# A change to a kernel

A Trainium2 kernel in Tile for eight cores. Each change is traced through the code before it is run; then its result is given, and at the end why.

## The inputs

From the reference program:

~~~python
kernel_name = 'mk_flamingo_gated_d1_seqx_r4_5b48bb'
~~~

The reference program's inputs, by name, type and shape, before any split over the cores:

~~~text
x: bfloat16 [4, 512, 512]
fside_BxS2xS2_0: bfloat16 [4, 512, 512]
ctx_1024: bfloat16 [4, 512, 256]
g_xattn: bfloat16 [1]
g_ffn: bfloat16 [1]
L0_ffn_gate_weight: bfloat16 [32, 512]
L0_ffn_gate_up_proj: bfloat16 [32, 384, 512]
L0_ffn_down_proj: bfloat16 [32, 512, 192]
~~~

## The kernel

This version passes the check below.

~~~python
from concourse import bass, mybir
from concourse.masks import make_identity
F32 = mybir.dt.float32
BF = mybir.dt.bfloat16
F16 = mybir.dt.float16
F32R = mybir.dt.float32r
ALU = mybir.AluOpType
AF = mybir.ActivationFunctionType
AX = mybir.AxisListType
EPS_Q = 1e-6
EPS_LN = 1e-5
QMAX = 127.0
MAGIC = 1536.0
CAP = 48
J = CAP // 16
NE = 32
EL = 4
def input_shard_spec():
    ab = ("core_a", "core_b")
    return {
        "x": (ab, "hbm", None),
        "fside_BxS2xS2_0": (ab, None, None),
        "ctx_1024": (ab, None, None),
        "L0_ffn_gate_up_proj": (("core_a", "core_b", "hbm"), None, None),
        "L0_ffn_down_proj": (("core_a", "core_b", "hbm"), None, None),
    }
def kernel(tc, ins, outs):
    nc = tc.nc
    with (
        nc.allow_low_precision(reason="bf16 matmul operands"),
        tc.sbuf_pool(name="sb", bufs=1) as sb,
        tc.sbuf_pool(name="sw", bufs=2) as sw,
        tc.psum_pool(name="pp", bufs=6) as pp,
        tc.psum_pool(name="pa", bufs=1) as pa,
    ):
        ET = mybir.EngineType
        with tc.manual_schedule(engines={ET.PE, ET.Activation, ET.DVE, ET.Pool}):
            emit(tc, nc, ins, outs, sb, sw, pp, pa)
def emit(tc, nc, ins, outs, sb, sw, pp, pa):
    V, S, G, T = nc.vector, nc.scalar, nc.gpsimd, nc.tensor
    def ps(shape, dt):
        return pp.tile(shape, dt, tag="mm", name="mm")
    fill_no = [0]
    def pf(shape, dt):
        fill_no[0] += 1
        return pa.tile(shape, dt, tag=f"acc{fill_no[0] % 2}", name="fill")
    ax_own = sb.tile([128, 4], F32, name="ax_own")
    ax_all = sb.tile([128, 8, 4], F32, name="ax_all")
    aa_own = sb.tile([128, 2], F32, name="aa_own")
    aa_all = sb.tile([128, 8, 2], F32, name="aa_all")
    snd = sb.tile([128, 2, 8, 8 * CAP], BF, name="snd")
    rcv = sb.tile([128, 2, 8, 8 * CAP], BF, name="rcv")
    ysnd = snd[:].rearrange("p h o f -> p (h o f)").rearrange("p (e j f) -> p e j f", e=EL, j=J)
    yrcv = sb.tile([128, EL, J, 512], BF, name="yrcv")
    x3 = sb.tile([128, 2, 512], BF, name="x3")
    xall = sb.tile([128, 2, 8, 512], BF, name="xall")
    x_sb = sb.tile([128, 2, 512], BF, name="x_sb")
    w_sb = sb.tile([128, 4, 512], BF, name="w_sb")
    dw_sb = sb.tile([128, 4, 256], BF, name="dw_sb")
    gw_sb = sb.tile([32, 512], BF, name="gw_sb")
    gx = sb.tile([128, 2], BF, name="gx")
    gup = sb.tile([128, EL, 3, 512], BF, name="gup")
    dwn = sb.tile([128, EL, 4, 192], BF, name="dwn")
    xd = ins["x"].rearrange("b t d -> (b t) d").rearrange("(t p) d -> t p d", p=128)
    wd_ = ins["fside_BxS2xS2_0"].rearrange("b t d -> (b t) d").rearrange("(r p) d -> p r d", p=128)
    cd = ins["ctx_1024"].rearrange("b t d -> (b t) d").rearrange("(r p) d -> p r d", p=128)
    nc.sync.dma_start(out=x_sb[:, 0], in_=xd[0])
    nc.scalar.dma_start(out=x_sb[:, 1], in_=xd[1])
    nc.sync.dma_start(out=w_sb[:], in_=wd_)
    nc.sync.dma_start(out=dw_sb[:], in_=cd)
    nc.sync.dma_start(out=gw_sb[:], in_=ins["L0_ffn_gate_weight"][:, :])
    gud = ins["L0_ffn_gate_up_proj"]
    for e in range(EL):
        nc.sync.dma_start(out=gup[:, e, 0], in_=gud[e, 0:128, :])
        nc.sync.dma_start(out=gup[:, e, 1], in_=gud[e, 192:320, :])
        nc.sync.dma_start(out=gup[0:64, e, 2], in_=gud[e, 128:192, :])
        nc.sync.dma_start(out=gup[64:128, e, 2], in_=gud[e, 320:384, :])
        nc.sync.dma_start(out=dwn[:, e], in_=ins["L0_ffn_down_proj"][e].rearrange("(m p) d -> p m d", p=128))
    nc.sync.dma_start(out=gx[:, 0:1], in_=ins["g_xattn"][None, :].to_broadcast([128, 1]))
    nc.sync.dma_start(out=gx[:, 1:2], in_=ins["g_ffn"][None, :].to_broadcast([128, 1]))
    idf = sb.tile([128, 128], F32, name="idf")
    idb = sb.tile([128, 128], BF, name="idb")
    idh = sb.tile([128, 128], F16, name="idh")
    dum = sb.tile([128, 4], F32, name="dum")
    mhalf = sb.tile([128, 4], F32, name="mhalf")
    half = sb.tile([128, 4], F32, name="half")
    V.memset(dum[:], 0.0)
    S.activation(dum[:, 1:2], dum[:, 0:1], AF.Silu)
    make_identity(nc, idf[:])
    V.memset(mhalf[:], -0.5)
    V.memset(half[:], 0.5)
    V.tensor_copy(idb[:], idf[:])
    V.tensor_copy(idh[:], idf[:])
    pid = nc.vector.partition_id()
    pb = nc.vector.snap((pid // 2) * 2)
    tri = sb.tile([128, 128], BF, name="tri")
    G.memset(tri[:], 0.0)
    G.affine_select(out=tri[:], in_=tri[:], compare_op=ALU.is_ge, fill=1.0, base=0, pattern=[[-1, 128]], channel_multiplier=1)
    onesb = sb.tile([128, 128], BF, name="onesb")
    G.memset(onesb[:], 1.0)
    onesf = sb.tile([128, 128], F32, name="onesf")
    G.memset(onesf[:], -1.0 / 512.0)
    iota = sb.tile([128, CAP, 8], BF, name="iota")
    G.iota(iota[:], pattern=[[1, CAP], [0, 8]], base=1, channel_multiplier=0, allow_small_or_imprecise_dtypes=True)
    lgb = sb.tile([128, 2, 41], F32, name="lgb")
    G.memset(lgb[:], -1e30)
    rst = sb.tile([128, 2, 41], F32, name="rst")
    G.memset(rst[:], 1.0)
    G.memset(rst[:, :, 32:33], 0.0)
    wgT = sb.tile([128, EL, 4, 384], BF, name="wgT")
    wdT = sb.tile([128, EL, 2, 512], BF, name="wdT")
    def unit_g(e, m):
        pt = pf([128, 4, 128], BF)
        for c in range(4):
            T.transpose(pt[:, c, :], gup[:, e, m, c * 128:(c + 1) * 128], idb[:])
        S.copy(wgT[:, e, :, m * 128:(m + 1) * 128], pt[:])
    def unit_d(e, hh):
        n = 128 if hh == 0 else 64
        pt = pf([n, 4, 128], BF)
        for m in range(4):
            T.transpose(pt[:, m, :], dwn[:, e, m, hh * 128:hh * 128 + n], idb[:])
        S.copy(wdT[0:n, e, hh, :], pt[:].rearrange("p a b -> p (a b)"))
    units = [(unit_g, e, m) for e in range(EL) for m in range(3)] + [(unit_d, e, hh) for e in range(EL) for hh in range(2)]
    def fill(n):
        for _ in range(n):
            if units:
                f, e, m = units.pop(0)
                f(e, m)
    def ln_tiles(nm):
        st = sb.tile([128, 2, 6], F32, name=nm + "st")
        mv = sb.tile([128, 2, 2], F32, name=nm + "mv")
        ve = sb.tile([128, 2], F32, name=nm + "ve")
        rstd = sb.tile([128, 2], F32, name=nm + "rstd")
        return st, mv, ve, rstd
    st1, mv, ve1, rstd = ln_tiles("l1")
    for t in range(2):
        V.bn_stats(st1[:, t, :], x_sb[:, t, :])
        V.bn_aggr(mv[:, t, :], st1[:, t, :])
    V.tensor_scalar(ve1[:], mv[:, :, 1], EPS_LN, None, ALU.add)
    G.tensor_tensor(rstd[:], ve1[:], mhalf[:, 0:2], ALU.pow)
    absw = sb.tile([128, 4, 512], BF, name="absw")
    absd = sb.tile([128, 4, 256], BF, name="absd")
    for r in range(2):
        S.activation(absw[:, 2 * r:2 * r + 2], w_sb[:, 2 * r:2 * r + 2], AF.Abs)
    S.activation(absd[:], dw_sb[:], AF.Abs)
    xnb = sb.tile([128, 2, 512], BF, name="xnb")
    for t in range(2):
        V.tensor_scalar(xnb[:, t, :], x_sb[:, t, :], mv[:, t, 0:1], rstd[:, t:t + 1], ALU.subtract, ALU.mult)
    pT = ps([128, 4, 256], BF)
    for t in range(2):
        for c in range(4):
            T.transpose(pT[:, c, t * 128:(t + 1) * 128], xnb[:, t, c * 128:(c + 1) * 128], idb[:])
    V.tensor_reduce(ax_own[:], pT[:], AX.X, ALU.max, apply_absolute_value=True)
    G8 = [list(range(8))]
    with tc.collective(
        replica_groups=G8,
        shared_outs=[ax_all[:], aa_all[:], rcv[:], yrcv[:], xall[:]],
        sems=10,
    ) as cc:
        sem = cc.sems
        def gather(own, alls, sm):
            inc = cc.remote_dma_broadcast_einops(alls[:], own[:], remote_sem=sm, repeat="R p f -> S p R f")
            cc.wait_inc(sm, inc, acquire=[alls[:]])
        def smooth(alls, rw, n, nm, mid):
            z = sb.tile([128, n], F32, name=nm + "z")
            s = sb.tile([128, n], F32, name=nm + "s")
            rs = sb.tile([128, n], F32, name=nm + "rs")
            V.scalar_tensor_tensor(z[:].unsqueeze(1), alls[:, bass.ds(pb, 1), :], EPS_Q, alls[:, bass.ds(pb + 1, 1), :], ALU.max, ALU.max)
            V.tensor_tensor(z[:], z[:], rw[:], ALU.mult)
            G.tensor_tensor(s[:], z[:], half[:, 0:n], ALU.pow)
            mid()
            V.tensor_scalar(s[:], s[:], EPS_Q, None, ALU.max)
            V.reciprocal(rs[:], s[:])
            return s, rs
        def bcast(dst, s, n):
            for c in range(n):
                T.matmul(dst[:, c * 128:(c + 1) * 128], s[:, c:c + 1].to_broadcast([128, 128]).bitcast(F32R), idf[:].bitcast(F32R),
                         start=True, stop=True)
        def colmax(absv, n, nm):
            c1 = sb.tile([128, 2, n * 128], BF, name=nm + "c1")
            c2 = sb.tile([128, n * 128], BF, name=nm + "c2")
            am = sb.tile([128, n], F32, name=nm + "am")
            rw = sb.tile([128, n], F32, name=nm + "rw")
            V.tensor_tensor(c1[:], absv[:, 0:2], absv[:, 2:4], ALU.max)
            V.tensor_tensor(c2[:], c1[:, 0], c1[:, 1], ALU.max)
            pW = ps([128, n, 128], BF)
            for c in range(n):
                T.transpose(pW[:, c, :], c2[:, c * 128:(c + 1) * 128], idb[:])
            V.tensor_reduce(am[:], pW[:], AX.X, ALU.max)
            V.tensor_scalar(am[:], am[:], EPS_Q, None, ALU.max)
            V.reciprocal(rw[:], am[:])
            return rw
        gather(ax_own, ax_all, sem[0])
        raw = colmax(absw[:], 4, "w")
        gwT = sb.tile([128, 4, 32], F32, name="gwT")
        pg = pf([128, 4, 32], BF)
        for c in range(4):
            T.transpose(pg[:, c, :], gw_sb[:, c * 128:(c + 1) * 128], idb[0:32, 0:32])
        S.copy(gwT[:], pg[:])
        pgs = pf([128, 32], F32)
        for c in range(4):
            T.matmul(pgs[:], onesf[:], gwT[:, c, :], start=c == 0, stop=c == 3)
        gws = sb.tile([128, 32], F32, name="gws")
        S.copy(gws[:], pgs[:])
        fill(3)
        rad = [None]
        def mid1():
            rad[0] = colmax(absd[:], 2, "d")
        s1, rs1 = smooth(ax_all, raw, 4, "s1", mid1)
        pS = ps([128, 512], F32)
        pR = ps([128, 512], F32)
        bcast(pS, s1, 4)
        bcast(pR, rs1, 4)
        Ssb = sb.tile([128, 512], F32, name="Ssb")
        S.copy(Ssb[:], pS[:])
        def row_scale(am, n, nm):
            sc = sb.tile([128, n], F32, name=nm + "sc")
            iv = sb.tile([128, n], F32, name=nm + "iv")
            V.tensor_scalar(sc[:], am, EPS_Q, 1.0 / QMAX, ALU.max, ALU.mult)
            V.reciprocal(iv[:], sc[:])
            return sc, iv
        xdT = sb.tile([128, 4, 256], BF, name="xdT")
        xs = sb.tile([128, 2, 512], F32, name="xs")
        xam = sb.tile([128, 2], F32, name="xam")
        xq = sb.tile([128, 2, 512], F16, name="xq")
        xdq = sb.tile([128, 2, 512], BF, name="xdq")
        ws = sb.tile([128, 4, 512], F32, name="ws")
        wam = sb.tile([128, 4], F32, name="wam")
        wsc = sb.tile([128, 4], F32, name="wsc")
        wiv = sb.tile([128, 4], F32, name="wiv")
        wqT = sb.tile([128, 4, 512], BF, name="wqT")
        def wmax(r):
            V.tensor_reduce(wam[:, r:r + 1], ws[:, r, :], AX.X, ALU.max, apply_absolute_value=True)
        def wrow(r):
            V.tensor_scalar(wsc[:, r:r + 1], wam[:, r:r + 1], EPS_Q, 1.0 / QMAX, ALU.max, ALU.mult)
            V.reciprocal(wiv[:, r:r + 1], wsc[:, r:r + 1])
        def wquant(r):
            q = sw.tile([128, 512], F16, name="wq")
            S.activation(q[:], ws[:, r, :], AF.Identity, bias=MAGIC, scale=wiv[:, r:r + 1])
            pt = ps([128, 4, 128], F16)
            for c in range(4):
                T.transpose(pt[:, c, :], q[:, c * 128:(c + 1) * 128], idh[:])
            return pt
        def wev(r, pt, eng):
            if eng == 0:
                V.tensor_scalar(wqT[:, :, r * 128:(r + 1) * 128], pt[:], -MAGIC, None, ALU.add)
            else:
                S.activation(wqT[:, :, r * 128:(r + 1) * 128], pt[:], AF.Identity, bias=-MAGIC)
        G.tensor_tensor(ws[:, 0, :], w_sb[:, 0, :], Ssb[:], ALU.mult)
        G.tensor_tensor(ws[:, 1, :], w_sb[:, 1, :], Ssb[:], ALU.mult)
        V.tensor_tensor(ws[:, 2, :], w_sb[:, 2, :], pS[:], ALU.mult)
        wmax(2)
        fill(2)
        for t in range(2):
            V.scalar_tensor_tensor(xs[:, t, :], x_sb[:, t, :], mv[:, t, 0:1], pR[:], ALU.subtract, ALU.mult)
            if t == 0:
                wrow(2)
                p2 = wquant(2)
            V.tensor_reduce(xam[:, t:t + 1], xs[:, t, :], AX.X, ALU.max, apply_absolute_value=True)
        wev(2, p2, 1)
        fill(1)
        wmax(0)
        V.tensor_tensor(xam[:], xam[:], rstd[:], ALU.mult)
        wrow(0)
        xsc, xiv = row_scale(xam[:], 2, "x")
        V.tensor_tensor(xiv[:], xiv[:], rstd[:], ALU.mult)
        p0 = wquant(0)
        V.tensor_tensor(ws[:, 3, :], w_sb[:, 3, :], pS[:], ALU.mult)
        for t in range(2):
            S.activation(xq[:, t, :], xs[:, t, :], AF.Identity, bias=MAGIC, scale=xiv[:, t:t + 1])
        wmax(3)
        px = []
        for t in range(2):
            V.tensor_scalar(xdq[:, t, :], xq[:, t, :], -MAGIC, xsc[:, t:t + 1], ALU.add, ALU.mult)
            pt = ps([128, 4, 128], BF)
            for c in range(4):
                T.transpose(pt[:, c, :], xdq[:, t, c * 128:(c + 1) * 128], idb[:])
            px.append(pt)
        wrow(3)
        wmax(1)
        wrow(1)
        p3 = wquant(3)
        wev(0, p0, 0)
        S.copy(xdT[:, :, 0:128], px[0][:])
        S.copy(xdT[:, :, 128:256], px[1][:])
        p1 = wquant(1)
        wev(3, p3, 1)
        wev(1, p1, 0)
        aT = sb.tile([128, 2, 256], F32, name="aT")
        for i in range(2):
            pG = ps([128, 256], F32)
            pU = ps([128, 256], F32)
            for (pp_, r) in (((pU, 2), (pG, 0)) if i == 0 else ((pU, 3), (pG, 1))):
                for k in range(4):
                    T.matmul(pp_[:], wqT[:, k, r * 128:(r + 1) * 128], xdT[:, k, :], start=k == 0, stop=k == 3)
            sg = sw.tile([128, 256], F32, name="sg")
            S.activation(sg[:], pG[:], AF.Silu, scale=wsc[:, i:i + 1])
            V.scalar_tensor_tensor(aT[:, i, :], pU[:], wsc[:, 2 + i:3 + i], sg[:], ALU.mult, ALU.mult)
            V.tensor_reduce(aa_own[:, i:i + 1], aT[:, i, :], AX.X, ALU.max, apply_absolute_value=True)
        gather(aa_own, aa_all, sem[1])
        G.tensor_tensor(gwT[:], gwT[:], gws[:].unsqueeze(1).to_broadcast([128, 4, 32]), ALU.add)
        tg = sb.tile([128, 2], F32, name="tg")
        S.activation(tg[:], gx[:], AF.Tanh)
        fill(5)
        s2, rs2 = smooth(aa_all, rad[0], 2, "s2", lambda: None)
        gwh = sb.tile([128, 4, 32], BF, name="gwh")
        gwl = sb.tile([128, 4, 32], BF, name="gwl")
        pS2 = ps([128, 256], F32)
        bcast(pS2, s2, 2)
        asT = sb.tile([128, 2, 256], F32, name="asT")
        for i in range(2):
            S.activation(asT[:, i, :], aT[:, i, :], AF.Copy, scale=rs2[:, i:i + 1])
        pA = ps([128, 2, 256], F32)
        for i in range(2):
            for t in range(2):
                T.transpose(pA[:, t, i * 128:(i + 1) * 128], asT[:, i, t * 128:(t + 1) * 128], idf[:])
        fill(1)
        dqT = sb.tile([128, 2, 512], BF, name="dqT")
        dss = sb.tile([128, 4, 256], F32, name="dss")
        dam = sb.tile([128, 4], F32, name="dam")
        dsc = sb.tile([128, 4], F32, name="dsc")
        div_ = sb.tile([128, 4], F32, name="div")
        ddq = sb.tile([128, 4, 256], BF, name="ddq")
        aam = sb.tile([128, 2], F32, name="aam")
        dq16 = sb.tile([128, 4, 256], F16, name="dq16")
        for hh in range(2):
            rr = slice(2 * hh, 2 * hh + 2)
            V.tensor_tensor(dss[:, rr], dw_sb[:, rr], pS2[:].unsqueeze(1).to_broadcast([128, 2, 256]), ALU.mult)
            V.tensor_reduce(dam[:, rr], dss[:, rr], AX.X, ALU.max, apply_absolute_value=True)
            V.tensor_scalar(dsc[:, rr], dam[:, rr], EPS_Q, 1.0 / QMAX, ALU.max, ALU.mult)
            V.reciprocal(div_[:, rr], dsc[:, rr])
            for r in (2 * hh, 2 * hh + 1):
                S.activation(dq16[:, r], dss[:, r], AF.Identity, bias=MAGIC, scale=div_[:, r:r + 1])
        G.tensor_copy(gwh[:], gwT[:])
        G.tensor_tensor(gwl[:], gwT[:], gwh[:], ALU.subtract)
        V.tensor_reduce(aam[:], pA[:], AX.X, ALU.max, apply_absolute_value=True)
        asc, aiv = row_scale(aam[:], 2, "a")
        aq = sb.tile([128, 2, 256], F16, name="aq")
        aqT = sb.tile([128, 2, 256], BF, name="aqT")
        pD = [ps([128, 2, 256], BF) for _ in range(2)]
        for r in range(4):
            V.tensor_scalar(ddq[:, r], dq16[:, r], -MAGIC, dsc[:, r:r + 1], ALU.add, ALU.mult)
            for c in range(2):
                T.transpose(pD[r // 2][:, c, (r % 2) * 128:(r % 2 + 1) * 128], ddq[:, r, c * 128:(c + 1) * 128], idb[:])
            if r == 1:
                S.copy(dqT[:, :, 0:256], pD[0][:])
        V.tensor_scalar(asc[:], asc[:], tg[:, 0:1], None, ALU.mult)
        for t in range(2):
            S.activation(aq[:, t, :], pA[:, t, :], AF.Identity, bias=MAGIC, scale=aiv[:, t:t + 1])
            pt = ps([128, 2, 128], F16)
            for c in range(2):
                T.transpose(pt[:, c, :], aq[:, t, c * 128:(c + 1) * 128], idh[:])
            V.tensor_scalar(aqT[:, :, t * 128:(t + 1) * 128], pt[:], -MAGIC, None, ALU.add)
        S.copy(dqT[:, :, 256:512], pD[1][:])
        S.activation(dum[:, 2:4], aq[:, :, 0], AF.Exp, scale=0.0)
        x2 = sb.tile([128, 2, 512], F32, name="x2")
        pOs = []
        for t in range(2):
            pO = ps([128, 512], F32)
            for k in range(2):
                T.matmul(pO[:], aqT[:, k, t * 128:(t + 1) * 128], dqT[:, k, :], start=k == 0, stop=k == 1)
            V.scalar_tensor_tensor(x2[:, t, :], pO[:], asc[:, t:t + 1], x_sb[:, t, :], ALU.mult, ALU.add)
        xh = sb.tile([128, 4, 256], BF, name="xh")
        xl = sb.tile([128, 4, 256], BF, name="xl")
        st2, mv2, ve2, rstd2 = ln_tiles("l2")
        pL = ps([128, 2, 32], F32)
        ptx = []
        for t in range(2):
            pt = ps([128, 4, 128], F32)
            for c in range(4):
                T.transpose(pt[:, c, :], x2[:, t, c * 128:(c + 1) * 128], idf[:])
            S.copy(xh[:, :, t * 128:(t + 1) * 128], pt[:])
            ptx.append(pt)
        for t in range(2):
            tt = slice(t * 128, (t + 1) * 128)
            V.bn_stats(st2[:, t, :], x2[:, t, :])
            V.bn_aggr(mv2[:, t, :], st2[:, t, :])
            if t == 1:
                V.tensor_scalar(ve2[:], mv2[:, :, 1], EPS_LN, None, ALU.add)
                G.tensor_tensor(rstd2[:], ve2[:], mhalf[:, 0:2], ALU.pow)
            V.tensor_tensor(xl[:, :, tt], ptx[t][:], xh[:, :, tt], ALU.subtract)
            for k in range(4):
                T.matmul(pL[:, t, :], xh[:, k, tt], gwh[:, k, :], start=k == 0, stop=False)
                T.matmul(pL[:, t, :], xh[:, k, tt], gwl[:, k, :], start=False, stop=False)
            for k in range(4):
                T.matmul(pL[:, t, :], xl[:, k, tt], gwh[:, k, :], start=False, stop=k == 3)
        x2n = sb.tile([128, 2, 512], BF, name="x2n")
        nmx = sb.tile([128, 2], F32, name="nmx")
        ex = sb.tile([128, 2, 41], F32, name="ex")
        V.tensor_copy(lgb[:, :, 0:32], pL[:])
        for t in range(2):
            V.max(lgb[:, t, 33:41], lgb[:, t, 0:32])
        V.scalar_tensor_tensor(nmx[:], lgb[:, :, 33], -1.0, rstd2[:], ALU.mult, ALU.mult)
        for t in range(2):
            S.activation(ex[:, t, :], lgb[:, t, :], AF.Exp, bias=nmx[:, t:t + 1], scale=rstd2[:, t:t + 1])
        S.activation(dum[:, 0:2], ex[:, :, 32], AF.Silu)
        for t in range(2):
            V.tensor_scalar(x2n[:, t, :], x2[:, t, :], mv2[:, t, 0:1], rstd2[:, t:t + 1], ALU.subtract, ALU.mult)
        fill(20)
        cuma = sb.tile([128, 2, 41], F32, name="cuma")
        fl = lambda ap: ap.rearrange("p t f -> p (t f)")
        V.tensor_tensor_scan(fl(cuma[:]), fl(rst[:]), fl(ex[:]), 0.0, ALU.mult, ALU.add)
        cum = cuma[:, :, 32:41]
        thr = sb.tile([128, 2], F32, name="thr")
        V.tensor_scalar(thr[:], cum[:, :, 8], 1e-12, 0.8, ALU.max, ALU.mult)
        kp = sb.tile([128, 2, 8], F32, name="kp")
        rep = sb.tile([128, 2, 32], F32, name="rep")
        cmb = sb.tile([128, 2, 32], F32, name="cmb")
        for t in range(2):
            V.scalar_tensor_tensor(kp[:, t, :], cum[:, t, 0:8], thr[:, t:t + 1], ex[:, t, 33:41], ALU.is_lt, ALU.mult)
        for t in range(2):
            V.match_replace(rep[:, t, :], kp[:, t, :], ex[:, t, 0:32], 0.0)
        msk = sb.tile([128, 2, 32], BF, name="msk")
        V.tensor_tensor(msk[:], ex[:, :, 0:32], rep[:], ALU.not_equal)
        pP = ps([128, 2, 32], F32)
        T.matmul(pP[:, 0, :], tri[:], msk[:, 0, :], start=True, stop=True)
        T.matmul(pP[:, 1, :], onesb[:], msk[:, 0, :], start=True, stop=False)
        T.matmul(pP[:, 1, :], tri[:], msk[:, 1, :], start=False, stop=True)
        G.tensor_tensor(cmb[:], ex[:, :, 0:32], rep[:], ALU.subtract)
        sk = sb.tile([128, 2], F32, name="sk")
        V.tensor_reduce(sk[:], kp[:], AX.X, ALU.add)
        vs = sb.tile([128, 2, EL, 8], BF, name="vs")
        for t in range(2):
            V.scalar_tensor_tensor(vs[:, t], pP[:, t, :].rearrange("p (o e) -> p e o", e=EL), 1.0,
                                   msk[:, t, :].rearrange("p (o e) -> p e o", e=EL), ALU.add, ALU.mult)
        P = sb.tile([128, 2, EL, CAP, 8], BF, name="P")
        PW = sb.tile([128, 2, EL, J, 128], BF, name="PW")
        wgt = sb.tile([128, 2, 32], F32, name="wgt")
        wv = wgt[:].rearrange("p t (o e) -> p t e o", e=EL)
        CT = sb.tile([128, EL, J, 2, 128], BF, name="CT")
        def onehot(e):
            for t in range(2):
                V.tensor_tensor(P[:, t, e], iota[:], vs[:, t, e].unsqueeze(1).to_broadcast([128, CAP, 8]), ALU.is_equal)
        def weigh(e):
            for t in range(2):
                G.tensor_tensor(PW[:, t, e].rearrange("p j (o s) -> p j s o", o=8), P[:, t, e].rearrange("p (j s) o -> p j s o", j=J),
                                wv[:, t, e].unsqueeze(1).unsqueeze(1).to_broadcast([128, J, 16, 8]), ALU.mult)
        sv = snd[:].rearrange("p h o (e c s) -> p h e c s o", e=2, c=4)
        rv = rcv[:].rearrange("p h o (e c s) -> p h e c o s", e=2, c=4)
        inc3 = [None]
        def dispatch(e):
            for c in range(4):
                pt = ps([128, CAP, 8], F32)
                for t in range(2):
                    T.matmul(pt[:], x2n[:, t, c * 128:(c + 1) * 128], P[:, t, e], start=t == 0, stop=t == 1)
                if c % 2 == 1:
                    V.tensor_copy(sv[:, e // 2, e % 2, c], pt[:])
                else:
                    S.copy(sv[:, e // 2, e % 2, c], pt[:])
        def send(h):
            inc3[0] = cc.remote_dma_broadcast_einops(rcv[:, h], snd[:, h], remote_sem=sem[2 + h], rearrange="R p S f -> S p R f")
        onehot(0)
        onehot(1)
        dispatch(0)
        V.tensor_scalar(sk[:], sk[:], 1e-12, None, ALU.max)
        V.reciprocal(sk[:], sk[:])
        V.tensor_scalar(sk[:], sk[:], tg[:, 1:2], None, ALU.mult)
        for t in range(2):
            G.tensor_scalar(wgt[:, t, :], cmb[:, t, :], sk[:, t:t + 1], None, ALU.mult)
        weigh(0)
        onehot(2)
        dispatch(1)
        send(0)
        weigh(1)
        onehot(3)
        dispatch(2)
        dispatch(3)
        weigh(2)
        send(1)
        cc.wait_inc(sem[2], inc3[0], acquire=[rcv[:, 0]])
        weigh(3)
        cc.wait_inc(sem[3], inc3[0], acquire=[rcv[:, 1]])
        acc = []
        pgu = {}
        def gmm(e, i):
            pt = ps([128, 8, CAP], F32)
            for c in range(4):
                T.matmul(pt[:], wgT[:, e, c, i * 128:(i + 1) * 128], rv[:, e // 2, e % 2, c], start=c == 0, stop=c == 3)
            pgu[e, i] = pt
        hs = {}
        jv = lambda ap: ap.rearrange("p r (j s) -> p r j s", j=J)
        def hidden(e, part):
            if part == 0:
                s_a = sw.tile([128, 8, CAP], BF, name="sa")
                h1 = sw.tile([128, J, 128], BF, name="h1")
                S.activation(s_a[:], pgu[e, 0][:], AF.Silu)
                V.tensor_tensor(h1[:].rearrange("p j (r s) -> p r j s", r=8), jv(s_a[:]), jv(pgu[e, 1][:]), ALU.mult)
                hs[e, 0] = h1
            else:
                s_c = sw.tile([64, 8, CAP], BF, name="scx")
                h2 = sw.tile([64, J, 128], BF, name="h2")
                S.activation(s_c[:], pgu[e, 2][0:64], AF.Silu)
                V.tensor_tensor(h2[:].rearrange("p j (r s) -> p r j s", r=8), jv(s_c[:]), jv(pgu[e, 2][64:128]), ALU.mult)
                hs[e, 1] = h2
        inc4 = [None]
        def down(e):
            for j in range(J):
                py = ps([128, 512], F32)
                T.matmul(py[:], hs[e, 0][:, j, :], wdT[:, e, 0, :], start=True, stop=False)
                T.matmul(py[:], hs[e, 1][:, j, :], wdT[0:64, e, 1, :], start=False, stop=True)
                if j % 2 == 0:
                    V.tensor_copy(ysnd[:, e, j, :], py[:])
                else:
                    S.copy(ysnd[:, e, j, :], py[:])
            inc4[0] = cc.remote_dma_broadcast_einops(yrcv[:, e], ysnd[:, e], remote_sem=sem[4 + e],
                                                     rearrange="R (S p) j f -> S (R p) j f", sizes={"p": 16})
        def ctrans(e):
            for j in range(J):
                pt = ps([128, 2, 128], BF)
                for t in range(2):
                    T.transpose(pt[:, t, :], PW[:, t, e, j, :], idb[:])
                if j % 2 == 0:
                    V.tensor_copy(CT[:, e, j], pt[:])
                else:
                    S.copy(CT[:, e, j], pt[:])
        def combine(e):
            cc.wait_inc(sem[4 + e], inc4[0], acquire=[yrcv[:, e]])
            if not acc:
                for t in range(2):
                    acc.append(pa.tile([128, 512], F32, tag=f"acc{t}", name=f"acc{t}"))
            for t in range(2):
                for j in range(J):
                    T.matmul(acc[t][:], CT[:, e, j, t, :], yrcv[:, e, j, :],
                             start=e == 0 and j == 0, stop=e == EL - 1 and j == J - 1)
        ctrans(0)
        for i in range(3):
            gmm(0, i)
        hidden(0, 0)
        hidden(0, 1)
        for e in range(EL):
            if e + 1 < EL:
                gmm(e + 1, 0)
                ctrans(e + 1)
            else:
                combine(0)
                combine(1)
            down(e)
            if e + 1 < EL:
                gmm(e + 1, 1)
                gmm(e + 1, 2)
                hidden(e + 1, 0)
                hidden(e + 1, 1)
        combine(2)
        combine(3)
        out = outs[0].rearrange("b t d -> (b t) d").rearrange("(r t p) d -> t p r d", t=2, p=128)
        for t in range(2):
            V.tensor_tensor(x3[:, t, :], acc[t][:], x2[:, t, :], ALU.add)
            inc5 = cc.remote_dma_broadcast_einops(xall[:, t], x3[:, t, :], remote_sem=sem[8 + t], repeat="R p f -> S p R f")
        for t in range(2):
            cc.wait_inc(sem[8 + t], inc5, acquire=[xall[:, t]])
        for t in range(2):
            nc.sync.dma_start(out=out[t], in_=xall[:, t])
~~~

## The check

Each version is built for the chip and then run in the instruction-level simulator with its race detector on. The run must end, and the outputs must be finite and agree with the reference within bounds. A version can fail by a data race, a semaphore race, a deadlock, NaN or inf, wrong values, a read of memory that it has not written, or a refusal by the build. The simulator fills memory that was never written with NaN and refuses most reads of bytes that still belong to an earlier tile. Tile gives a tile its slot at its first write; tiles of one tag take their slots in the order in which the code first writes them, while other ready work may be reordered; a deadlock over slots is found when the kernel is built.

## Change 1, to the kernel above

~~~diff
--- before.py
+++ after.py
@@ -120,6 +120,10 @@
         for m in range(4):
             T.transpose(pt[:, m, :], dwn[:, e, m, hh * 128:hh * 128 + n], idb[:])
         S.copy(wdT[0:n, e, hh, :], pt[:].rearrange("p a b -> p (a b)"))
+    h2s = [sb.tile([128, J, 128], BF, name=f"h2s{i}") for i in range(2)]
+    for i in range(2):
+        G.memset(h2s[i][:], 0.0)
+    G.memset(wdT[64:128, :, 1, :], 0.0)
     units = [(unit_g, e, m) for e in range(EL) for m in range(3)] + [(unit_d, e, hh) for e in range(EL) for hh in range(2)]
     def fill(n):
         for _ in range(n):
@@ -150,6 +154,10 @@
     for t in range(2):
         for c in range(4):
             T.transpose(pT[:, c, t * 128:(t + 1) * 128], xnb[:, t, c * 128:(c + 1) * 128], idb[:])
+    wc = sb.tile([128, 3, 512], BF, name="wc")
+    dc = sb.tile([128, 3, 256], BF, name="dc")
+    for i in range(2):
+        V.tensor_tensor(wc[:, i], absw[:, 2 * i], absw[:, 2 * i + 1], ALU.max)
     V.tensor_reduce(ax_own[:], pT[:], AX.X, ALU.max, apply_absolute_value=True)
     G8 = [list(range(8))]
     with tc.collective(
@@ -163,56 +171,56 @@
             cc.wait_inc(sm, inc, acquire=[alls[:]])
         def smooth(alls, rw, n, nm, mid):
             z = sb.tile([128, n], F32, name=nm + "z")
-            s = sb.tile([128, n], F32, name=nm + "s")
-            rs = sb.tile([128, n], F32, name=nm + "rs")
+            s = sb.tile([128, 2 * n], F32, name=nm + "s")
+            sh = sb.tile([128, 2 * n], BF, name=nm + "sh")
+            sl = sb.tile([128, 2 * n], BF, name=nm + "sl")
             V.scalar_tensor_tensor(z[:].unsqueeze(1), alls[:, bass.ds(pb, 1), :], EPS_Q, alls[:, bass.ds(pb + 1, 1), :], ALU.max, ALU.max)
             V.tensor_tensor(z[:], z[:], rw[:], ALU.mult)
-            G.tensor_tensor(s[:], z[:], half[:, 0:n], ALU.pow)
+            G.tensor_tensor(s[:, 0:n], z[:], half[:, 0:n], ALU.pow)
             mid()
-            V.tensor_scalar(s[:], s[:], EPS_Q, None, ALU.max)
-            V.reciprocal(rs[:], s[:])
-            return s, rs
-        def bcast(dst, s, n):
+            V.tensor_scalar(s[:, 0:n], s[:, 0:n], EPS_Q, None, ALU.max)
+            V.reciprocal(s[:, n:2 * n], s[:, 0:n])
+            V.tensor_copy(sh[:], s[:])
+            V.tensor_tensor(sl[:], s[:], sh[:], ALU.subtract)
+            return s, sh, sl
+        def bcast(dst, sh, sl, c0, n):
             for c in range(n):
-                T.matmul(dst[:, c * 128:(c + 1) * 128], s[:, c:c + 1].to_broadcast([128, 128]).bitcast(F32R), idf[:].bitcast(F32R),
-                         start=True, stop=True)
-        def colmax(absv, n, nm):
-            c1 = sb.tile([128, 2, n * 128], BF, name=nm + "c1")
-            c2 = sb.tile([128, n * 128], BF, name=nm + "c2")
-            am = sb.tile([128, n], F32, name=nm + "am")
-            rw = sb.tile([128, n], F32, name=nm + "rw")
-            V.tensor_tensor(c1[:], absv[:, 0:2], absv[:, 2:4], ALU.max)
-            V.tensor_tensor(c2[:], c1[:, 0], c1[:, 1], ALU.max)
+                o = dst[:, c * 128:(c + 1) * 128]
+                T.matmul(o, sh[:, c0 + c:c0 + c + 1].to_broadcast([128, 128]), idb[:], start=True, stop=False)
+                T.matmul(o, sl[:, c0 + c:c0 + c + 1].to_broadcast([128, 128]), idb[:], start=False, stop=True)
+        gather(ax_own, ax_all, sem[0])
+        def colT(c2, n):
             pW = ps([128, n, 128], BF)
             for c in range(n):
                 T.transpose(pW[:, c, :], c2[:, c * 128:(c + 1) * 128], idb[:])
+            return pW
+        def colinv(pW, n, nm):
+            am = sb.tile([128, n], F32, name=nm + "am")
+            rw = sb.tile([128, n], F32, name=nm + "rw")
             V.tensor_reduce(am[:], pW[:], AX.X, ALU.max)
             V.tensor_scalar(am[:], am[:], EPS_Q, None, ALU.max)
             V.reciprocal(rw[:], am[:])
             return rw
-        gather(ax_own, ax_all, sem[0])
-        raw = colmax(absw[:], 4, "w")
-        gwT = sb.tile([128, 4, 32], F32, name="gwT")
-        pg = pf([128, 4, 32], BF)
-        for c in range(4):
-            T.transpose(pg[:, c, :], gw_sb[:, c * 128:(c + 1) * 128], idb[0:32, 0:32])
-        S.copy(gwT[:], pg[:])
-        pgs = pf([128, 32], F32)
-        for c in range(4):
-            T.matmul(pgs[:], onesf[:], gwT[:, c, :], start=c == 0, stop=c == 3)
-        gws = sb.tile([128, 32], F32, name="gws")
-        S.copy(gws[:], pgs[:])
-        fill(3)
+        V.tensor_tensor(wc[:, 2], wc[:, 0], wc[:, 1], ALU.max)
+        pWT = colT(wc[:, 2], 4)
+        for i in range(2):
+            V.tensor_tensor(dc[:, i], absd[:, 2 * i], absd[:, 2 * i + 1], ALU.max)
+        V.tensor_tensor(dc[:, 2], dc[:, 0], dc[:, 1], ALU.max)
+        pDT = colT(dc[:, 2], 2)
+        fill(5)
+        raw = colinv(pWT, 4, "w")
         rad = [None]
         def mid1():
-            rad[0] = colmax(absd[:], 2, "d")
-        s1, rs1 = smooth(ax_all, raw, 4, "s1", mid1)
+            rad[0] = colinv(pDT, 2, "d")
+        _, sh1, sl1 = smooth(ax_all, raw, 4, "s1", mid1)
         pS = ps([128, 512], F32)
         pR = ps([128, 512], F32)
-        bcast(pS, s1, 4)
-        bcast(pR, rs1, 4)
+        pS_ = ps([128, 512], F32)
+        bcast(pS, sh1, sl1, 0, 4)
+        bcast(pS_, sh1, sl1, 0, 4)
+        bcast(pR, sh1, sl1, 4, 4)
         Ssb = sb.tile([128, 512], F32, name="Ssb")
-        S.copy(Ssb[:], pS[:])
+        S.copy(Ssb[:], pS_[:])
         def row_scale(am, n, nm):
             sc = sb.tile([128, n], F32, name=nm + "sc")
             iv = sb.tile([128, n], F32, name=nm + "iv")
@@ -234,9 +242,14 @@
         def wrow(r):
             V.tensor_scalar(wsc[:, r:r + 1], wam[:, r:r + 1], EPS_Q, 1.0 / QMAX, ALU.max, ALU.mult)
             V.reciprocal(wiv[:, r:r + 1], wsc[:, r:r + 1])
-        def wquant(r):
+        def wq_(r, eng):
             q = sw.tile([128, 512], F16, name="wq")
-            S.activation(q[:], ws[:, r, :], AF.Identity, bias=MAGIC, scale=wiv[:, r:r + 1])
+            if eng == 1:
+                S.activation(q[:], ws[:, r, :], AF.Identity, bias=MAGIC, scale=wiv[:, r:r + 1])
+            else:
+                V.tensor_scalar(q[:], ws[:, r, :], wiv[:, r:r + 1], MAGIC, ALU.mult, ALU.add)
+            return q
+        def wtr(q):
             pt = ps([128, 4, 128], F16)
             for c in range(4):
                 T.transpose(pt[:, c, :], q[:, c * 128:(c + 1) * 128], idh[:])
@@ -246,29 +259,31 @@
                 V.tensor_scalar(wqT[:, :, r * 128:(r + 1) * 128], pt[:], -MAGIC, None, ALU.add)
             else:
                 S.activation(wqT[:, :, r * 128:(r + 1) * 128], pt[:], AF.Identity, bias=-MAGIC)
-        G.tensor_tensor(ws[:, 0, :], w_sb[:, 0, :], Ssb[:], ALU.mult)
-        G.tensor_tensor(ws[:, 1, :], w_sb[:, 1, :], Ssb[:], ALU.mult)
+        for r in (0, 3, 1):
+            G.tensor_tensor(ws[:, r, :], w_sb[:, r, :], Ssb[:], ALU.mult)
+        fill(2)
         V.tensor_tensor(ws[:, 2, :], w_sb[:, 2, :], pS[:], ALU.mult)
+        V.scalar_tensor_tensor(xs[:, 0, :], x_sb[:, 0, :], mv[:, 0, 0:1], pR[:], ALU.subtract, ALU.mult)
         wmax(2)
-        fill(2)
-        for t in range(2):
-            V.scalar_tensor_tensor(xs[:, t, :], x_sb[:, t, :], mv[:, t, 0:1], pR[:], ALU.subtract, ALU.mult)
-            if t == 0:
-                wrow(2)
-                p2 = wquant(2)
+        V.scalar_tensor_tensor(xs[:, 1, :], x_sb[:, 1, :], mv[:, 1, 0:1], pR[:], ALU.subtract, ALU.mult)
+        wrow(2)
+        q2 = wq_(2, 1)
+        p2 = wtr(q2)
+        for t in range(2):
             V.tensor_reduce(xam[:, t:t + 1], xs[:, t, :], AX.X, ALU.max, apply_absolute_value=True)
         wev(2, p2, 1)
-        fill(1)
         wmax(0)
         V.tensor_tensor(xam[:], xam[:], rstd[:], ALU.mult)
         wrow(0)
         xsc, xiv = row_scale(xam[:], 2, "x")
         V.tensor_tensor(xiv[:], xiv[:], rstd[:], ALU.mult)
-        p0 = wquant(0)
-        V.tensor_tensor(ws[:, 3, :], w_sb[:, 3, :], pS[:], ALU.mult)
+        q0 = wq_(0, 1)
+        p0 = wtr(q0)
+        wmax(3)
         for t in range(2):
             S.activation(xq[:, t, :], xs[:, t, :], AF.Identity, bias=MAGIC, scale=xiv[:, t:t + 1])
-        wmax(3)
+        wev(0, p0, 0)
+        wrow(3)
         px = []
         for t in range(2):
             V.tensor_scalar(xdq[:, t, :], xq[:, t, :], -MAGIC, xsc[:, t:t + 1], ALU.add, ALU.mult)
@@ -276,45 +291,64 @@
             for c in range(4):
                 T.transpose(pt[:, c, :], xdq[:, t, c * 128:(c + 1) * 128], idb[:])
             px.append(pt)
-        wrow(3)
+        q3 = wq_(3, 1)
         wmax(1)
         wrow(1)
-        p3 = wquant(3)
-        wev(0, p0, 0)
         S.copy(xdT[:, :, 0:128], px[0][:])
         S.copy(xdT[:, :, 128:256], px[1][:])
-        p1 = wquant(1)
-        wev(3, p3, 1)
-        wev(1, p1, 0)
+        q1 = wq_(1, 0)
         aT = sb.tile([128, 2, 256], F32, name="aT")
-        for i in range(2):
-            pG = ps([128, 256], F32)
-            pU = ps([128, 256], F32)
-            for (pp_, r) in (((pU, 2), (pG, 0)) if i == 0 else ((pU, 3), (pG, 1))):
-                for k in range(4):
-                    T.matmul(pp_[:], wqT[:, k, r * 128:(r + 1) * 128], xdT[:, k, :], start=k == 0, stop=k == 3)
+        def gu(r):
+            pt = ps([128, 256], F32)
+            for k in range(4):
+                T.matmul(pt[:], wqT[:, k, r * 128:(r + 1) * 128], xdT[:, k, :], start=k == 0, stop=k == 3)
+            return pt
+        def act(i, pG, pU):
             sg = sw.tile([128, 256], F32, name="sg")
             S.activation(sg[:], pG[:], AF.Silu, scale=wsc[:, i:i + 1])
             V.scalar_tensor_tensor(aT[:, i, :], pU[:], wsc[:, 2 + i:3 + i], sg[:], ALU.mult, ALU.mult)
             V.tensor_reduce(aa_own[:, i:i + 1], aT[:, i, :], AX.X, ALU.max, apply_absolute_value=True)
+        p3 = wtr(q3)
+        p1 = wtr(q1)
+        pG0 = gu(0)
+        pU0 = gu(2)
+        wev(3, p3, 1)
+        wev(1, p1, 0)
+        act(0, pG0, pU0)
+        pU1 = gu(3)
+        pG1 = gu(1)
+        act(1, pG1, pU1)
         gather(aa_own, aa_all, sem[1])
-        G.tensor_tensor(gwT[:], gwT[:], gws[:].unsqueeze(1).to_broadcast([128, 4, 32]), ALU.add)
+        fill(3)
+        gwT = sb.tile([128, 4, 32], F32, name="gwT")
+        pg = pf([128, 4, 32], BF)
+        for c in range(4):
+            T.transpose(pg[:, c, :], gw_sb[:, c * 128:(c + 1) * 128], idb[0:32, 0:32])
+        S.copy(gwT[:], pg[:])
+        pgs = pf([128, 32], F32)
         tg = sb.tile([128, 2], F32, name="tg")
         S.activation(tg[:], gx[:], AF.Tanh)
-        fill(5)
-        s2, rs2 = smooth(aa_all, rad[0], 2, "s2", lambda: None)
+        fill(1)
+        s2, sh2, sl2 = smooth(aa_all, rad[0], 2, "s2", lambda: None)
+        gws = sb.tile([128, 32], F32, name="gws")
         gwh = sb.tile([128, 4, 32], BF, name="gwh")
         gwl = sb.tile([128, 4, 32], BF, name="gwl")
         pS2 = ps([128, 256], F32)
-        bcast(pS2, s2, 2)
+        pS2_ = ps([128, 256], F32)
+        bcast(pS2, sh2, sl2, 0, 2)
+        bcast(pS2_, sh2, sl2, 0, 2)
         asT = sb.tile([128, 2, 256], F32, name="asT")
         for i in range(2):
-            S.activation(asT[:, i, :], aT[:, i, :], AF.Copy, scale=rs2[:, i:i + 1])
+            S.activation(asT[:, i, :], aT[:, i, :], AF.Copy, scale=s2[:, 2 + i:3 + i])
+        Ssb2 = sb.tile([128, 256], F32, name="Ssb2")
+        S.copy(Ssb2[:], pS2_[:])
         pA = ps([128, 2, 256], F32)
         for i in range(2):
             for t in range(2):
                 T.transpose(pA[:, t, i * 128:(i + 1) * 128], asT[:, i, t * 128:(t + 1) * 128], idf[:])
-        fill(1)
+        for c in range(4):
+            T.matmul(pgs[:], onesf[:], gwT[:, c, :], start=c == 0, stop=c == 3)
+        S.copy(gws[:], pgs[:])
         dqT = sb.tile([128, 2, 512], BF, name="dqT")
         dss = sb.tile([128, 4, 256], F32, name="dss")
         dam = sb.tile([128, 4], F32, name="dam")
@@ -323,36 +357,55 @@
         ddq = sb.tile([128, 4, 256], BF, name="ddq")
         aam = sb.tile([128, 2], F32, name="aam")
         dq16 = sb.tile([128, 4, 256], F16, name="dq16")
-        for hh in range(2):
-            rr = slice(2 * hh, 2 * hh + 2)
-            V.tensor_tensor(dss[:, rr], dw_sb[:, rr], pS2[:].unsqueeze(1).to_broadcast([128, 2, 256]), ALU.mult)
-            V.tensor_reduce(dam[:, rr], dss[:, rr], AX.X, ALU.max, apply_absolute_value=True)
-            V.tensor_scalar(dsc[:, rr], dam[:, rr], EPS_Q, 1.0 / QMAX, ALU.max, ALU.mult)
-            V.reciprocal(div_[:, rr], dsc[:, rr])
-            for r in (2 * hh, 2 * hh + 1):
-                S.activation(dq16[:, r], dss[:, r], AF.Identity, bias=MAGIC, scale=div_[:, r:r + 1])
-        G.tensor_copy(gwh[:], gwT[:])
-        G.tensor_tensor(gwl[:], gwT[:], gwh[:], ALU.subtract)
-        V.tensor_reduce(aam[:], pA[:], AX.X, ALU.max, apply_absolute_value=True)
-        asc, aiv = row_scale(aam[:], 2, "a")
         aq = sb.tile([128, 2, 256], F16, name="aq")
         aqT = sb.tile([128, 2, 256], BF, name="aqT")
+        asc = sb.tile([128, 2], F32, name="asc")
+        aiv = sb.tile([128, 2], F32, name="aiv")
+        G.tensor_tensor(dss[:, 2:4], dw_sb[:, 2:4], Ssb2[:].unsqueeze(1).to_broadcast([128, 2, 256]), ALU.mult)
+        V.tensor_tensor(dss[:, 0:2], dw_sb[:, 0:2], pS2[:].unsqueeze(1).to_broadcast([128, 2, 256]), ALU.mult)
+        V.tensor_reduce(dam[:, 0:2], dss[:, 0:2], AX.X, ALU.max, apply_absolute_value=True)
+        V.tensor_reduce(aam[:], pA[:], AX.X, ALU.max, apply_absolute_value=True)
+        V.tensor_scalar(dsc[:, 0:2], dam[:, 0:2], EPS_Q, 1.0 / QMAX, ALU.max, ALU.mult)
+        V.tensor_scalar(asc[:], aam[:], EPS_Q, 1.0 / QMAX, ALU.max, ALU.mult)
+        V.reciprocal(div_[:, 0:2], dsc[:, 0:2])
+        V.reciprocal(aiv[:], asc[:])
+        V.tensor_reduce(dam[:, 2:4], dss[:, 2:4], AX.X, ALU.max, apply_absolute_value=True)
+        S.activation(dq16[:, 0], dss[:, 0], AF.Identity, bias=MAGIC, scale=div_[:, 0:1])
+        S.activation(dq16[:, 1], dss[:, 1], AF.Identity, bias=MAGIC, scale=div_[:, 1:2])
+        for t in range(2):
+            S.activation(aq[:, t, :], pA[:, t, :], AF.Identity, bias=MAGIC, scale=aiv[:, t:t + 1])
+        V.tensor_scalar(dsc[:, 2:4], dam[:, 2:4], EPS_Q, 1.0 / QMAX, ALU.max, ALU.mult)
+        V.tensor_scalar(ddq[:, 0], dq16[:, 0], -MAGIC, dsc[:, 0:1], ALU.add, ALU.mult)
+        V.reciprocal(div_[:, 2:4], dsc[:, 2:4])
+        V.tensor_scalar(ddq[:, 1], dq16[:, 1], -MAGIC, dsc[:, 1:2], ALU.add, ALU.mult)
+        V.tensor_scalar(asc[:], asc[:], tg[:, 0:1], None, ALU.mult)
+        V.tensor_scalar(dq16[:, 2], dss[:, 2], div_[:, 2:3], MAGIC, ALU.mult, ALU.add)
+        S.activation(dq16[:, 3], dss[:, 3], AF.Identity, bias=MAGIC, scale=div_[:, 3:4])
+        V.tensor_scalar(ddq[:, 2], dq16[:, 2], -MAGIC, dsc[:, 2:3], ALU.add, ALU.mult)
         pD = [ps([128, 2, 256], BF) for _ in range(2)]
-        for r in range(4):
-            V.tensor_scalar(ddq[:, r], dq16[:, r], -MAGIC, dsc[:, r:r + 1], ALU.add, ALU.mult)
+        pq = []
+        def dtr(r):
             for c in range(2):
                 T.transpose(pD[r // 2][:, c, (r % 2) * 128:(r % 2 + 1) * 128], ddq[:, r, c * 128:(c + 1) * 128], idb[:])
-            if r == 1:
-                S.copy(dqT[:, :, 0:256], pD[0][:])
-        V.tensor_scalar(asc[:], asc[:], tg[:, 0:1], None, ALU.mult)
-        for t in range(2):
-            S.activation(aq[:, t, :], pA[:, t, :], AF.Identity, bias=MAGIC, scale=aiv[:, t:t + 1])
+        dtr(0)
+        dtr(1)
+        for t in range(2):
             pt = ps([128, 2, 128], F16)
             for c in range(2):
                 T.transpose(pt[:, c, :], aq[:, t, c * 128:(c + 1) * 128], idh[:])
-            V.tensor_scalar(aqT[:, :, t * 128:(t + 1) * 128], pt[:], -MAGIC, None, ALU.add)
+            pq.append(pt)
+        S.copy(dqT[:, :, 0:256], pD[0][:])
+        V.tensor_scalar(ddq[:, 3], dq16[:, 3], -MAGIC, dsc[:, 3:4], ALU.add, ALU.mult)
+        dtr(2)
+        dtr(3)
+        for t in range(2):
+            V.tensor_scalar(aqT[:, :, t * 128:(t + 1) * 128], pq[t][:], -MAGIC, None, ALU.add)
         S.copy(dqT[:, :, 256:512], pD[1][:])
         S.activation(dum[:, 2:4], aq[:, :, 0], AF.Exp, scale=0.0)
+        G.tensor_tensor(gwT[:], gwT[:], gws[:].unsqueeze(1).to_broadcast([128, 4, 32]), ALU.add)
+        G.tensor_copy(gwh[:], gwT[:])
+        G.tensor_tensor(gwl[:], gwT[:], gwh[:], ALU.subtract)
+        fill(2)
         x2 = sb.tile([128, 2, 512], F32, name="x2")
         pOs = []
         for t in range(2):
@@ -371,6 +424,7 @@
                 T.transpose(pt[:, c, :], x2[:, t, c * 128:(c + 1) * 128], idf[:])
             S.copy(xh[:, :, t * 128:(t + 1) * 128], pt[:])
             ptx.append(pt)
+        fill(3)
         for t in range(2):
             tt = slice(t * 128, (t + 1) * 128)
             V.bn_stats(st2[:, t, :], x2[:, t, :])
@@ -396,7 +450,6 @@
         S.activation(dum[:, 0:2], ex[:, :, 32], AF.Silu)
         for t in range(2):
             V.tensor_scalar(x2n[:, t, :], x2[:, t, :], mv2[:, t, 0:1], rstd2[:, t:t + 1], ALU.subtract, ALU.mult)
-        fill(20)
         cuma = sb.tile([128, 2, 41], F32, name="cuma")
         fl = lambda ap: ap.rearrange("p t f -> p (t f)")
         V.tensor_tensor_scan(fl(cuma[:]), fl(rst[:]), fl(ex[:]), 0.0, ALU.mult, ALU.add)
@@ -460,6 +513,7 @@
         weigh(0)
         onehot(2)
         dispatch(1)
+        fill(20)
         send(0)
         weigh(1)
         onehot(3)
@@ -488,16 +542,16 @@
                 hs[e, 0] = h1
             else:
                 s_c = sw.tile([64, 8, CAP], BF, name="scx")
-                h2 = sw.tile([64, J, 128], BF, name="h2")
+                h2 = h2s[e % 2]
                 S.activation(s_c[:], pgu[e, 2][0:64], AF.Silu)
-                V.tensor_tensor(h2[:].rearrange("p j (r s) -> p r j s", r=8), jv(s_c[:]), jv(pgu[e, 2][64:128]), ALU.mult)
+                V.tensor_tensor(h2[0:64].rearrange("p j (r s) -> p r j s", r=8), jv(s_c[:]), jv(pgu[e, 2][64:128]), ALU.mult)
                 hs[e, 1] = h2
         inc4 = [None]
         def down(e):
             for j in range(J):
                 py = ps([128, 512], F32)
                 T.matmul(py[:], hs[e, 0][:, j, :], wdT[:, e, 0, :], start=True, stop=False)
-                T.matmul(py[:], hs[e, 1][:, j, :], wdT[0:64, e, 1, :], start=False, stop=True)
+                T.matmul(py[:], hs[e, 1][:, j, :], wdT[:, e, 1, :], start=False, stop=True)
                 if j % 2 == 0:
                     V.tensor_copy(ysnd[:, e, j, :], py[:])
                 else:
~~~

### Trace

1. Hunks in order.
 - (a) `h2s` adds two `[128, J, 128]` BF tiles in `sb`, zeroed on Pool. `wdT[64:128, :, 1, :]` is zeroed on Pool.
 - (b) `wc`, `dc` in `sb`; two pairwise maxima move ahead of `ax_own`.
 - (c) `smooth` returns `s` of width 2n plus bf16 halves `sh`, `sl`. `bcast` becomes two bf16 matmuls per column. `colmax` splits into `colT` and `colinv`; `pS_` is a new PSUM tile of tag `mm`; the `gwT` block moves; the fills become `fill(5)`.
 - (d) `wquant` splits into `wq_` and `wtr`. `ws` rows 0, 3, 1 go to Pool and row 2 stays on Vector.
 - (e) `gu`, `act`, a new order of `wtr`, then `gwT`, `pg`, `pgs`, `pS2_`, `Ssb2`.
 - (f) The down-projection quantisation is reordered, with `dtr` and `pq`.
 - (g) `fill(3)` goes after the x2 transposes; `fill(20)` moves after `dispatch(1)`.
 - (h) `hidden` writes `h2[0:64]` and `down` contracts over 128 rows.

2. Zero padding (a, h). Does the 128-row matmul read unwritten rows? Rows 64 to 127 of the left side come from `G.memset(h2s[i][:], 0.0)`, and those of the right side from `G.memset(wdT[64:128, :, 1, :], 0.0)`. Rows 0 to 63 come from `V.tensor_tensor(h2[0:64]...` and `S.copy(wdT[0:n, e, hh, :], ...)` with n = 64. The padding contributes 0 × 0. Both operands are bf16, start at partition 0 and span 128 partitions.

3. Reuse of `h2s[e % 2]`. `hidden(2, 1)` overwrites `h2s[0]`, which `down(0)` reads. On PE, `down(0)` is written in trip e=0 and `hidden(2)` comes at the end of trip e=1, so the write waits for earlier matmuls that need nothing from it. `hidden(3)` stands to `down(1)` in the same way. This is an ordinary write-after-read that Tile tracks; there is no cycle.

4. bf16 broadcast (c). Does a later `start=True` destroy a partial sum? The Trainium skill's PSUM page says a first matmul clears the written bits of its whole bank, though not the data. Each column block issues start, then the accumulating `sl` matmul, before the next block starts, and PE matmuls complete in order. Block c is finished when block c+1 clears the bits. All blocks are written and closed.
 Precision: `sl = s - sh` leaves roughly 2^-17 relative error. That is tiny beside the 1/127 quantisation step, and only values sitting on a rounding edge can flip.

5. `s` in `smooth`. Columns 0..n-1 come from the Pool `pow`, then the Vector max; columns n..2n-1 from `V.reciprocal(s[:, n:2 * n], ...)`. `V.tensor_copy(sh[:], s[:])` follows both. `bcast(pR, sh1, sl1, 4, 4)` reads columns 4 to 7, the reciprocals. `scale=s2[:, 2 + i:3 + i]` reads columns 2 and 3 of 4. The indices fit.

6. `mm` slots, six, by first write: 1 `pT`, 2 `pWT`, 3 `pDT`, 4 `pS`, 5 `pS_`, 6 `pR`, 7 `p2`, 8 `p0`, 9 and 10 `px`, 11 `p3`, 12 `p1`, 13 `pG0`, 14 `pU0`, 15 `pU1`, 16 `pG1`. Does any need a slot whose last reader comes later?
 - 7 follows `ax_own`; 8 and 9 follow the two `colinv` reads.
 - 10 needs `pS`, now read only by `ws[:, 2]`, early on Vector.
 - 11 needs `S.copy(Ssb[:], pS_[:])`; 12 needs the two `xs` operations.
 - 13 needs `wev(2, p2, 1)`; 14 needs `wev(0, p0, 0)`, which precedes `xdq`.
 - 15 and 16 need the `xdT` copies, ahead of `wev(3, p3, 1)` on Scalar.
 Every reader precedes the dependent work on its queue.

7. Second half of the slots: 17 `pS2`, 18 `pS2_`, 19 `pA`, 20 `pD[0]`, 21 and 22 the `aq` transposes, 23 `pD[1]`. `pD[1]` is created early but first written by `dtr(2)`, so it takes its slot last.
 - 17 and 18 follow `wev` of rows 3 and 1; 19 to 22 follow the two `act` calls.
 - 23 needs `pS2`, freed by `dss[:, 0:2]`.
 - 24 `pO` needs `pS2_`, freed by the `Ssb2` copy; 25 needs `pA`, freed by the `aq` activations.
 - 26 needs the `dqT[:, :, 0:256]` copy; 27 and 28 (`ptx[1]`, `pL`) need the `aqT` operations; 29 `pP` needs the second `dqT` copy.
 - The dispatch tiles reuse 24 to 29, whose readers (`x2`, `xl`, `lgb`, `vs`) precede `onehot(0)` on Vector.
 No cycle appears.

8. The `pa` tags, one slot each. Could `pgs`, created before `fill(1)` and written after it, collide? Fills before `pg` number 5+2+3 = 10, so `pg` is number 11 (`acc1`), `pgs` is 12 (`acc0`), and the `fill(1)` tile is 13 (`acc1`). The next `acc0` tile is number 14 in `fill(2)`, after the `pgs` matmuls and `S.copy(gws[:], pgs[:])`. Tile 13 waits only for the `gwT` copy. The late write therefore crosses no tile of its own tag.

9. Unit count. There are 12 + 8 = 20 units; 5+2+3+1+2+3 = 16 run early and `fill(20)` takes the last four, expert 2 and 3 `unit_d`. They finish on PE and Scalar before `ctrans(0)`, `down(0)` and the final `acc` tiles. Nothing reads `wdT` before `down`.

10. Queue cycles in (d, e). Scalar: q2, `wev` 2, q0, xq, q3, `xdT`, `wev` 3, Silu. PE: p2, p0, px, p3, p1, gu 0, 2, 3, 1. Vector: `wev` 0, `xdq`, `wmax(1)`, q1, `wev` 1, `act(0)`. p1 needs q1, which is ahead of `wev(1)` on Vector; q1 needs Pool's row 1, third of `(0, 3, 1)`. The two `wq` buffers: q3 waits for the p2 transposes and q1 for those of p0, both early on PE. `gu(0)` needs `xdT`, which Scalar writes without needing `gu`. The order advances.

11. Queue cycles in (f). Pool's `dss[:, 2:4]` needs `Ssb2`, copied before the `gws` copy. Scalar's `dq16[:, 3]` needs `div_[:, 2:4]`, which on Vector follows `ddq[:, 0]`; that needs only `dq16[:, 0]`, ahead on Scalar. `ddq[:, 3]` precedes `dtr(2)` and `dtr(3)`. `dqT[:, :, 0:256]` needs `dtr(0)` and `dtr(1)` only. `gwT` is changed by Pool after the `pgs` matmuls read it, and `gwh`, `gwl` are made before `pL`. All inputs have earlier writers.

12. Legality. Pool reads only SBUF (`Ssb`, `Ssb2`, `dw_sb`, `gws`), respecting the PSUM page's rule that GpSimd cannot touch PSUM. Vector operations take at most one PSUM tensor. `V.tensor_scalar(q[:], ..., wiv[:, r:r + 1], MAGIC, ...)` pairs a pointer scalar with an immediate. fp16 at 1536 has unit spacing, so it rounds to integers as Scalar did. The name `dam` occurs twice, but the first tile is dead after `colinv(pDT, 2, "d")`, before the second is written.

13. Space. `wc`+`dc` (4608 bytes) replace `c1`, `c2` of equal size, and `h2s` replaces the two `h2` buffers. Net growth is `Ssb2` at 1024 bytes and a few small tiles. Collective semaphores and their waits are unchanged.

14. Weighing. No fault was found. The riskiest new access is `pgs`, written after another fill; `S.copy(gws[:], pgs[:])` before `fill(2)` closes it. The bf16 split leaves a small numerical risk. The forecast is a pass.

Verdict before the run: it passes the check (chance of passing: 87 in 100).

### Result

The version passed the check.

## Why change 1 passed

A near version read memory that it had not written, or went out of bounds:

~~~text
concourse.bass_interp.WorkerFailure: Worker process crashed during simulation: 1 (exit code 1), 2 (exit code 1), 3 (exit code 1), 4 (exit code 1), 5 (exit code 1), 6 (exit code 1), 7 (exit code 1), 8 (exit code 1)
Worker 1 raised RuntimeError: Attempt to read data for sbuf tensor ax_all_109 (id: 7) accessed memory that's uninitialized
(The other workers' errors are in this exception's `raised`, and on stderr.)
~~~

From that version to this one:

~~~diff
--- before.py
+++ after.py
@@ -189,4 +189,5 @@
                 T.matmul(o, sh[:, c0 + c:c0 + c + 1].to_broadcast([128, 128]), idb[:], start=True, stop=False)
                 T.matmul(o, sl[:, c0 + c:c0 + c + 1].to_broadcast([128, 128]), idb[:], start=False, stop=True)
+        gather(ax_own, ax_all, sem[0])
         def colT(c2, n):
             pW = ps([128, n, 128], BF)
~~~

The place most easily broken is `ax_all`. Only `remote_dma_broadcast_einops(alls[:], own[:], ...)` inside `gather` fills it, and that helper also declares the count with `cc.wait_inc(sm, inc, acquire=[alls[:]])`. Its first reader is the `V.scalar_tensor_tensor(z[:].unsqueeze(1), alls[:, bass.ds(pb, 1), :], ...)` in `smooth`, called for `s1`.

The change deletes `gather(ax_own, ax_all, sem[0])` after the definition of `colmax` and adds it again after that of `bcast`, ahead of `colT` and of `smooth(ax_all, raw, 4, "s1", mid1)`. The near version lacks exactly that added line. Nothing else writes `ax_all`, and its run stopped with "sbuf tensor ax_all_109 ... accessed memory that's uninitialized"; the `s1` read is the only reader of that buffer.

The rule is in the section on the check and in the message: a read of never-written SBUF bytes such as this one is refused. `wait_inc` executes nothing itself; it makes this core's later accesses of `alls` wait, so the call must come before the reader in the code, as it does here.

The rest holds too: the second gather, `gather(aa_own, aa_all, sem[1])`, precedes `smooth(aa_all, ...)`, and the zeroed rows of `h2s` and `wdT` cover the 128-row contraction.

On a chip. No chip run of this version is shown, and a pass in the simulator leaves that open.

The trace in hindsight. The forecast was right, but no step tested who fills `ax_all` after the call moved; step 13 says only "Collective semaphores and their waits are unchanged", which holds, since `sem[0]`'s gather line crosses only function definitions, which emit nothing, and is still emitted right after the `ax_own` reduction. Step 1 did not list that move.

Recounted: step 13's "`wc`+`dc` (4608 bytes) replace `c1`, `c2` of equal size": 3·512·2 + 3·256·2 is 4608, and the old pairs total 3072 + 1536, so that is right; `h2s`, 2·3·128·2 = 1536 bytes, replaces the two `h2` buffers evenly, as the step says. Step 6's slots and step 9's unit count recount correctly (16 early units, four late).

The pass settles the slot and bf16-split doubts in the simulator.

To carry over. When a change deletes and re-adds a block that contains a collective's send and its declared wait, check that the call still stands once, before the first read of the buffer it fills.
